# A change to a kernel

A Trainium2 kernel in raw Bass. Each change is traced through the code before it is run; then its result is given, and at the end why.

## The inputs

The reference program's inputs, by name, type and shape:

~~~text
x: float32 [12500, 96]
src: int32 [400000]
dst: int32 [400000]
edge_attr_16: float32 [400000, 16]
L0_gnn_W1: float32 [96, 96]
L0_gnn_att_src1: float32 [96]
L0_gnn_att_dst1: float32 [96]
L0_gnn_b1: float32 [96]
L0_gnn_W2: float32 [96, 96]
L0_gnn_att_src2: float32 [96]
L0_gnn_att_dst2: float32 [96]
L0_gnn_b2: float32 [96]
L0_gnn_gn_weight: float32 [96]
L0_gnn_gn_bias: float32 [96]
L0_gnn_gn_mean_scale: float32 [96]
~~~

## The kernel

This version passes the check below. Parts that the changes do not touch are left out, as marked.

~~~python
from contextlib import ExitStack
import concourse.bass as bass
from concourse import mybir
P = 128
C = 96
BLOCK = 125
BPW = 4
WIN = BLOCK * BPW
ROW = C + 3
SUMS = C + 2
STATE = C + 3
SLOPE_ATT = 0.2
# ... lines 13 to 17 left out
CT = 25
# ... lines 19 to 21 left out
W = 64
CE = CT * P
# ... lines 24 to 36 left out
HI = 50
KN = 2 * HI
CODE = JW * HI
SW = 32
# ... lines 41 to 44 left out
DW = 256
DB = 5
DCAP = DW * DB
DLOW = DCAP - 128
DMAX = DCAP + 64
# ... lines 50 to 54 left out
PAIRS = KN // 2
# ... lines 56 to 60 left out
I32 = mybir.dt.int32
BF16 = mybir.dt.bfloat16
U8 = mybir.dt.uint8
AX = mybir.AxisListType.X
# ... lines 65 to 67 left out
    def start(self, ins):
        ins.then_inc(self.sem, 1)
        self.n += 1
    def settle(self):
        self.eng.wait_ge(self.sem, self.turn + self.n)
    def link(self, ins):
        self.start(ins)
        self.settle()
# ... lines 76 to 82 left out
def gat_kernel(nc, x, src, dst, W1, as1, ad1, b1, W2, as2, ad2, b2, gn_w, gn_b, gn_ms, out):
    N = x.shape[0]
    E = src.shape[0]
    NW = N // WIN
    TILES = E // P
    NCH = TILES // CT
    NG = NCH * GROUPS
    assert N % WIN == 0 and E % P == 0 and x.shape[1] == C
    assert TILES % CT == 0 and NCH <= P
    FIRST_TAIL = HEAD_CHUNKS - 1
    TAIL_CHUNKS = NCH - FIRST_TAIL
# ... lines 94 to 96 left out
    assert NT <= COL_TILES and COL_TILES == COL_GROUPS * BLOCK and NB < NCH
    assert N == BLOCK * KN and BUILT >= HEAD_CHUNKS * CE and TAIL_CHUNKS >= RING + DB * BLOCK_TURNS
    def chunks_of(l):
        return NCH if l == 0 else TAIL_CHUNKS
    def first_of(l):
        return 0 if l == 0 else FIRST_TAIL
    with ExitStack() as ctx:
# ... lines 104 to 112 left out
        dst_pad = dram("dst_pad", [E + 2], I32)
        counts_d = dram("counts_d", [BLOCK, (DMAX + SW) * KN // 4])
        BXW = BPW * C
        acc = sb("acc", [P, N + W])
# ... lines 117 to 126 left out
        minus = sb("minus", [P, 2], I32)
# ... lines 128 to 137 left out
        first_i = sb("first_i", [P, NG], I32)
        first_f = sb("first_f", [P, NG])
        first_all = sb("first_all", [P, NG])
        viol = sb("viol", [P, 4])
        flag = sb("flag", [P, 1], I32)
        head_big = sb("head_big", [P, 1])
        flag_two = sb("flag_two", [P, 1], I32)
        head_viol = sb("head_viol", [1, 8])
        node_a = sb("node_a", [P, 2, KN])
# ... lines 147 to 149 left out
        offs = sb("offs", [1, RING, 16], I32)
        masked = sb("masked", [P, 3])
        t_int = sb("t_int", [P, RING, 4, P], I32)
# ... lines 153 to 159 left out
        arena = sb("arena", [P, 2 * CE])
        row_v, row_next = arena[:, 0:CE], arena[:, CE:2 * CE]
        fr = sb("fr", [P, 4])
        c_idx = sb("c_idx", [P, RING, CT], I32)
# ... lines 164 to 172 left out
        g_src = sb("g_src", [P, 1], I32)
        g_dst = sb("g_dst", [P, 1], I32)
        g_dstrow = sb("g_dstrow", [P, P], I32)
        g_sidx = sb("g_sidx", [P, 1], I32)
# ... lines 177 to 203 left out
        last_i = last_i.bitcast(I32)
        bins, oh_lo, oh_code, junk_b = parts(arena, 2 * SW * KN // 4, 2 * HALF * CODE // 2, 2 * HALF * CODE // 2, SW * KN // 4)
        bulk = parts(arena[:, 2 * SW * KN // 4:], *([COL_GROUPS * P] * 4))
        bulk_i = [bulk[k].bitcast(I32) for k in range(2)]
# ... lines 208 to 212 left out
        iota_wide_i = arena[:, 0:CODE].bitcast(I32)
        t_first, t_last, iota_wide, bases, carries = parts(spare, COL_TILES, COL_TILES, CODE, NB + 1, NB + 1)
        t_first, t_last, bases, carries = t_first.bitcast(I32), t_last.bitcast(I32), bases.bitcast(I32), carries.bitcast(I32)
# ... lines 216 to 223 left out
        counts = arena.bitcast(U8).rearrange("p (d k) -> p k d", k=KN)
# ... lines 225 to 247 left out
        pad_written firsts_in first_row first_spread check_in check_done centred square_used edges_done flag_psum flag_ready
        wt_psum wt_copied square_made var_ready std_ready acc_clear
# ... lines 250 to 252 left out
        prep_in prep_made turned idx_ready dl_ready expanded onehot_turned onehot_copied awin_split own_psum own_ready
        v_col v_turned local_ready ends_turned chains_ready chains_turned m_ready m_turned
        scored factor_ready scaled summed added
        tiles_in zero_filled flag_two_ready
# ... lines 257 to 273 left out
        def since(eng, sem_, value):
            if not isinstance(value, int) or value > 0:
                eng.wait_ge(s[sem_] if isinstance(sem_, str) else sem_, value)
# ... lines 277 to 297 left out
        def over_first(eng, turn, chain=None, per_round=0):
# ... lines 299 to 308 left out
            for c in range(rounds * RING, NCH):
# ... lines 310 to 338 left out
            with eng.Else():
                general(l)
        def window_starts(engine, c):
            _, starts = nc.values_load_multi_w_load_instructions(
                first_i[0:1, bass.ds(c * GROUPS, GROUPS)], engines=(engine,), min_val=0, max_val=N - 1,
                skip_runtime_bounds_check_because="the flag sends targets outside of the nodes and wider spans to the general path")
            return starts
        def of_window(ap, w):
            return ap[bass.ds(w * WIN, WIN), :].rearrange("(p b) c -> p b c", b=BPW)
        def cols(w):
            return bass.ds(w * WIN, WIN)
        x_loads = [(w, min(X_LOAD, NW - w)) for w in range(0, NW, X_LOAD)]
        block = ctx.enter_context(nc.Block())
        @block.sync
        def _(sp):
            def passed():
                sp.sem_inc(s["sp_passed"], 1)
            for k, (w, n) in enumerate(x_loads):
                sp.dma_start(big[0:BLOCK, w * BXW:(w + n) * BXW].rearrange("p (w c) -> p w c", c=BXW),
                             x[w * WIN:(w + n) * WIN, :].rearrange("(w p b) c -> p w (b c)", p=BLOCK, b=BPW)).then_inc(x_loaded[k], 16)
            def column(ap):
                return ap.rearrange("(c a) -> c a", a=1)
            for to, of in ((wraw[0:C, 0, :], W1), (wraw[0:C, 1, :], W2),
                           (avec[0:C, 0:1], column(as1)), (avec[0:C, 1:2], column(ad1)),
                           (avec[0:C, 2:3], column(as2)), (avec[0:C, 3:4], column(ad2)),
                           (gn[0:C, 0:1], column(b1)), (gn[0:C, 1:2], column(b2)),
                           (gn[0:C, 2:3], column(gn_w)), (gn[0:C, 3:4], column(gn_b)), (gn[0:C, 4:5], column(gn_ms))):
                sp.dma_start(to, of).then_inc(s["weights_in"], 16)
            by_tile = dst[0:BUILT].rearrange("(t a) -> a t", a=P)
            sp.dma_start(t_first[0:1, 0:NT], by_tile[0:1, :], allow_slow_non_contiguous=True).then_inc(s["tiles_in"], 16)
            sp.dma_start(t_last[0:1, 0:NT], by_tile[P - 1:P, :], allow_slow_non_contiguous=True).then_inc(s["tiles_in"], 16)
# ... lines 370 to 383 stand in the diff
                    sp.wait_ge(s["y_ready"], l * NW + w + 1)
                    passed()
                    sp.dma_start(y_d[l][:, cols(w)], Y[0:C, r, :]).then_inc(ring["y_written"][r], 16)
                    sp.wait_ge(s["tab_copied"], l * NW + w + 1)
                    passed()
                    sp.dma_start(of_window(table, w), tabs[0:BLOCK, r, :, :]).then_inc(ring["table_written"][r], 16)
                over(sp, NW, turn)
            def fast(l):
                count, base = chunks_of(l), first_of(l)
                def load_indices(i, r):
                    if not exists(count, i, r):
                        return
                    c = base + i * RING + r
                    q = l * NCH + i * RING + r
                    since(sp, "prep_made", q)
                    passed()
                    for k, (ap, shift) in enumerate(((src, 0), (dst_pad, 1), (dst_pad, 2), (dst_pad, 0))):
                        sp.dma_start(t_int[0:CT, r, k, :], ap[bass.ds(c * CE + shift, CE)].rearrange("(t p) -> t p", p=P)).then_inc(s["prep_in"], 16)
                def load_windows(i, r):
                    if not exists(count, i, r):
                        return
                    starts = window_starts(mybir.EngineType.SP, base + i * RING + r)
                    since(sp, "awin_split", l * NCH + i * RING + r + 1 - RING)
                    passed()
                    for k, first in enumerate(starts):
                        sp.dma_start(a_win[0:W, r, k, :], table[bass.ds(first, W), C + 1:ROW]).then_inc(ring["awin_in"][r], 16)
                def load_columns():
                    for k, ap in enumerate((src, dst)):
                        sp.dma_start(bulk_i[k][0:BLOCK, :].rearrange("p (g e) -> p g e", g=COL_GROUPS),
                                     ap[0:COL_TILES * P].rearrange("(g p e) -> p g e", p=BLOCK, e=P)).then_inc(s["cols_in"], 16)
                def flush(i, r):
                    if not exists(NB, i, r):
                        return
                    c = i * RING + r
                    sp.wait_ge(s["binned"], BT * (c + 1))
                    passed()
                    since(sp, "flushed", 16 * c)
                    passed()
                    _, (at,) = nc.values_load_multi_w_load_instructions(bases[0:1, bass.ds(c, 1)], engines=(mybir.EngineType.SP,), min_val=0, max_val=DMAX,
                        skip_runtime_bounds_check_because="the flag sends targets outside of the nodes and wider spans to the general path")
                    sp.dma_start(counts_d[:, bass.ds(at * (KN // 4), SW * KN // 4)], bins_w[0:BLOCK, r % 2, :]).then_inc(s["flushed"], 16)
                def load_head(b, u):
                    if u == 0:
                        sp.wait_ge(s["head_free"], b + 1)
                        passed()
                        sp.dma_start(arena[0:BLOCK, :], counts_d[:, bass.ds(b * (DW * KN // 4), DW * KN // 4)]).then_inc(s["counts_in"], 16)
                    first = H_PER_TURN * (u - HEAD_FIRST + 1)
                    for j in range(first, first + H_PER_TURN) if u > HEAD_FIRST - 2 else ():
                        if not 0 <= j < NW:
                            continue
                        if j >= HP:
                            sp.wait_ge(s["applied"], b * PAIRS + BPW // 2 * (j - HP + 1))
                        passed()
                        sp.dma_start(head_h[0:BLOCK, j % HP, :, :],
                                     table[0:N, :].rearrange("(p k) c -> p k c", k=KN)[:, j * BPW:(j + 1) * BPW, :]).then_inc(head_in[j % HP], 16)
                def turn(i, r, head=None):
                    load_indices(*step(i, r, 3))
                    load_windows(*step(i, r, 2))
                    if l == 0:
# ... lines 443 to 455 stand in the diff
                else:
                    sp.dma_start(node_a[0:BLOCK, 0, :], table[0:N, C + 1:C + 2].rearrange("(p k) c -> p (k c)", k=KN),
                                 allow_slow_non_contiguous=True).then_inc(s["node_in"], 16)
                    sp.dma_start(head_a[:, :, :], table[0:DCAP, C + 1:ROW].rearrange("(b p) c -> p b c", p=P),
                                 allow_slow_non_contiguous=True).then_inc(s["node_in"], 16)
                    over_tail(sp, turn)
            def general(l):
                all_landed(sp, "table_written", NW, l + 1)
                def make_state(w):
                    since(sp, g[l]["gi_written"], 16 * w)
                    passed()
                    sp.dma_start(g_init[0:BLOCK, :, :], of_window(table, w)).then_inc(g[l]["gi_in"], 16)
                    sp.wait_ge(g[l]["gi_ready"], w + 1)
                    passed()
                    sp.dma_start(of_window(state, w), g_init[0:BLOCK, :, :]).then_inc(g[l]["gi_written"], 16)
                make_state(0)
                with sp.Fori(1, NW) as w:
                    make_state(w)
                def tile(t):
                    since(sp, g[l]["e_scattered"], 16 * t)
                    passed()
                    sp.dma_start(g_src[:, :], src[bass.ds(t * P, P)].rearrange("(p a) -> p a", a=1)).then_inc(g[l]["e_src"], 16)
                    sp.dma_start(g_dst[:, :], dst[bass.ds(t * P, P)].rearrange("(p a) -> p a", a=1)).then_inc(g[l]["e_dst"], 16)
                    sp.dma_start(g_dstrow[:, :], dst[bass.ds(t * P, P)].rearrange("(a p) -> a p", a=1).to_broadcast([P, P])).then_inc(g[l]["e_dstrow"], 16)
                tile(0)
                with sp.Fori(1, TILES) as t:
                    tile(t)
                sp.wait_ge(g[l]["e_scattered"], 16 * TILES)
                def read_state(w):
                    since(sp, g[l]["gb_turned"], w)
                    passed()
                    sp.dma_start(g_init[0:BLOCK, :, :], of_window(state, w)).then_inc(g[l]["gb_in"], 16)
                read_state(0)
                with sp.Fori(1, NW) as w:
                    read_state(w)
                sp.wait_ge(g[l]["gb_copied"], NW)
            def load_inputs(l):
                all_landed(sp, "y_written", NW, l + 1)
                sp.wait_ge(s["edges_done"], l + 1)
                for row in range(2):
                    sp.dma_start(z_col[0:BLOCK, row, :], acc[C + row:C + row + 1, 0:N]).then_inc(s["z_moved"], 16)
                def load(i, r):
                    if not exists(NW, i, r):
                        return
                    w = i * RING + r
                    since(sp, "h_spread", l * NW + w + 1 - RING)
                    passed()
                    sp.dma_start(Y[0:C, r, :], y_d[l][:, cols(w)]).then_inc(ring["y_in"][r], 16)
                for r in range(RING):
                    load(0, r)
                sp.wait_ge(s["z_split"], l + 1)
                for k in range(PARTS):
# ... lines 508 to 517 stand in the diff
            load_inputs(0)
            store_windows(1)
            sp.wait_ge(s["flag_two_ready"], 1)
            unordered = sp.value_load(flag_two[0:1, 0:1], min_val=0, max_val=1)
            edges(sp, unordered, fast, general, 1)
            load_inputs(1)
            sp.wait_ge(s["gn_ready"], 2)
            def load_last(i, r):
                w = i * RING + r
                since(sp, "v_ready", w + 1 - RING)
                passed()
                sp.dma_start(res[0:C, r, :], y_d[0][:, cols(w)]).then_inc(ring["y_in"][r], 16)
                pi, pr = step(i, r, -RING)
                if exists(NW, pi, pr):
                    sp.wait_ge(ring["table_written"][pr], 16 * rounds_of(NW, 2, pi, pr))
                    passed()
                sp.dma_start(xout[0:BLOCK, r, :, :], of_window(x, w)).then_inc(ring["x_in"][r], 16)
            over(sp, NW, load_last)
        @block.gpsimd
        def _(pool):
            made = Chain(pool, s["own_pool"])
            made.link(pool.memset(ident[:, :], 0.0))
            made.link(pool.memset(ones[:, :], 1.0))
            made.link(pool.memset(zeros[:, :], 0.0))
            made.link(pool.memset(ones_b[:, :], 1.0))
            made.link(pool.affine_select(out=ident[:, :], in_=ident[:, :], compare_op=ALU.not_equal, fill=1.0, base=0,
                                         pattern=[[-1, P]], channel_multiplier=1))
            made.link(pool.affine_select(out=lower[:, :], in_=ones[:, :], compare_op=ALU.is_gt, fill=0.0, base=0,
                                         pattern=[[-1, P]], channel_multiplier=1))
            made.link(pool.memset(wext[:, :, :], 0.0))
            made.link(pool.memset(wext[C:C + 1, :, C:C + 1], 1.0))
            made.link(pool.memset(minus[:, :], -1))
# ... lines 550 to 555 left out
            pool.memset(acc[:, :], 0.0).then_inc(s["acc_clear"], 1)
            last_node = pool.to_reg(N - 1)
            def fast(l):
                def turn(i, r):
                    q = l * NCH + i * RING + r
# ... lines 561 to 595 left out
        def _(act):
            own = Chain(act, s["own_scalar"])
# ... lines 598 to 609 left out
            def fast(l):
                own = Chain(act, own_sems["scalar", "fast", l])
                count = chunks_of(l)
                def indices(i, r):
                    if not exists(count, i, r):
                        return
                    q = l * NCH + i * RING + r
                    act.wait_ge(s["turned"], q + 1)
                    own.link(act.activation(c_dl[:, r, :, :], psT[:, CT:3 * CT].rearrange("p (k t) -> p k t", k=2), ACT.Copy))
                    own.link(act.activation(chain_pen[0:1, r, :, :], psT[0:1, PENS:PENS + 2 * CT].rearrange("p (k t) -> p k t", k=2), ACT.Copy))
# ... lines 620 to 626 left out
                def own_scores(i, r, k):
                    if not exists(count, i, r):
                        return
                    q = l * NCH + i * RING + r
# ... lines 631 to 634 left out
                def clear(c, r):
                    since(act, "flushed", 16 * (c + 1))
                    since(act, "carried", c + 1)
                    act.activation(bins_w[0:BLOCK, r % 2, :], zeros[0:BLOCK, 0:1].to_broadcast([BLOCK, SW * KN // 4]), ACT.Copy).then_inc(s["bins_clear"], 1)
                def carry(i, r):
# ... lines 640 to 647 left out
                    act.activation(bins[0:BLOCK, r % 2, 0:KN], bins[0:BLOCK, 1 - r % 2, bass.ds(at * KN, KN)], ACT.Copy,
# ... lines 649 to 656 left out
                def no_edge(b, j):
                    act.wait_ge(s["counts_in"], 16 * (b + 1))
                    for h in range(2):
                        n = 2 * j + h
                        if n >= 2:
                            act.wait_ge(s["topped"], b * KN + 2 * (n - 1))
# ... lines 663 to 687 left out
                def turn(i, r, head=None):
                    q = l * NCH + i * RING + r
# ... lines 690 to 709 left out
                    own.link(act.activation(c_w[:, PAIR[r], :], c_s[:, 1, :], ACT.Exp))
# ... lines 711 to 717 left out
                if l == 0:
# ... lines 719 to 722 left out
                    over_first(act, turn, own, 3 * RING)
                else:
                    act.wait_ge(s["node_made"], 1)
                    over_tail(act, turn, own, 3 * RING)
                for k in range(GROUPS):
                    scale((count - 1) // RING, (count - 1) % RING, k)
            def general(l):
# ... lines 730 to 732 left out
                with act.Fori(0, NW) as w:
                    act.wait_ge(g[l]["gb_turned"], w + 1)
                    act.activation(acc[0:STATE - 1, cols(w)], psT[0:STATE - 1, 0:WIN], ACT.Copy).then_inc(g[l]["gb_copied"], 1)
            def finish(l):
                def bias(i, r):
# ... lines 738 to 741 left out
                    act.activation(acc[0:C, cols(w)], acc[0:C, cols(w)], ACT.Identity, bias=gn[0:C, l:l + 1],
# ... lines 743 to 750 left out
                def turn(i, r):
# ... lines 752 to 755 left out
                    act.activation(junk[0:C, PAIR[r], :], acc[0:C, cols(w)], ACT.Square, bias=stat[0:C, 8:9],
# ... lines 757 to 763 left out
                own.link(act.activation(stat[0:C, 8:9], win_sum[0:C, 0, 0:1], ACT.Copy, scale=-1.0 / WIN))
# ... lines 765 to 768 left out
            def affine(l, i, r):
                w = i * RING + r
                since(act, "y_ready" if l == 0 else "v_ready", (NW if l == 0 else 0) + w + 1 - RING)
                act.activation(lin[0:C, r, :], acc[0:C, cols(w)], ACT.Identity, bias=stat[0:C, 6:7], scale=stat[0:C, 5:6]).then_inc(s["lin_ready"], 1)
# ... lines 773 to 823 left out
        def _(pe):
# ... lines 825 to 841 left out
            def fast(l):
                count = chunks_of(l)
                def turn_indices(i, r):
                    if not exists(count, i, r):
                        return
                    q = l * NCH + i * RING + r
                    pe.wait_ge(s["prep_made"], q + 1)
# ... lines 849 to 855 left out
                def turn_onehot(i, r, k):
                    if not exists(count, i, r):
                        return
                    q = l * NCH + i * RING + r
# ... lines 860 to 865 left out
                def choose(i, r, k):
                    if not exists(count, i, r):
                        return
                    q = l * NCH + i * RING + r
# ... lines 870 to 882 left out
                def sum_windows(i, r, k):
                    if not exists(count, i, r):
                        return
                    q = l * NCH + i * RING + r
# ... lines 887 to 958 left out
                def turn(i, r, head=None):
                    q = l * NCH + i * RING + r
# ... lines 961 to 1055 left out
            pe.matmul(psE[0:1, 0:1], viol[0:NCH, 0:1], ones[0:NCH, 0:1], start=True, stop=True).then_inc(s["flag_psum"], 1)
# ... lines 1057 to 1059 left out
            finish(0)
            over(pe, NW, lambda i, r: project(1, i, r))
            pe.wait_ge(s["flag_two_ready"], 1)
            unordered = pe.value_load(flag_two[0:1, 0:1], min_val=0, max_val=1)
            edges(pe, unordered, fast, general, 1)
            finish(1)
            def last_turn(i, r):
                w = i * RING + r
                pe.wait_ge(s["v_ready"], w + 1)
                since(pe, "out_ready", w + 1 - 2)
                for b in range(BPW):
                    last = pe.transpose(bank_tab[PAIR[r]][0:BLOCK, b * C:(b + 1) * C], Y[0:C, r, b:WIN:BPW], ident[0:C, 0:C])
                last.then_inc(s["v_back"], 1)
            over(pe, NW, last_turn)
        @block.vector
        def _(dve):
            own = Chain(dve, s["own_vector"])
            link = own.link
            def split_in_parts(link, parts, whole, rest):
                link(dve.tensor_copy(parts[:, 0], whole))
                link(dve.tensor_tensor(rest, whole, parts[:, 0], ALU.subtract))
                link(dve.tensor_copy(parts[:, 1], rest))
                link(dve.tensor_tensor(parts[:, 2], rest, parts[:, 1], ALU.subtract))
            def fast(l):
                own = Chain(dve, own_sems["vector", "fast", l])
                link = own.link
                count, base = chunks_of(l), first_of(l)
                bld = Chain(dve, own_build)
                head_own = Chain(dve, own_head)
                def prepare(i, r):
                    if not exists(count, i, r):
# ... lines 1091 to 1097 stand in the diff
                    own.start(dve.tensor_copy(t_flt[0:CT, b, 0:2, :], t_int[0:CT, b, 0:2, :]))
                    link(dve.tensor_scalar(t_seg[0:CT, b, 0:2, :], t_flt[0:CT, b, 2:4, :], -BIG, None, ALU.mult))
                    to_end, to_start = t_seg[0:CT, b, 0, ::-1], t_seg[0:CT, b, 1, :]
                    own.start(dve.tensor_tensor_scan(t_seg[0:CT, b, 2, ::-1], to_end, to_end, 0.0, ALU.min, ALU.min))
                    link(dve.tensor_tensor_scan(t_seg[0:CT, b, 3, :], to_start, to_start, 0.0, ALU.min, ALU.min))
                    dve.sem_inc(s["prep_made"], 1)
                def localise(i, r):
                    if not exists(count, i, r):
                        return
                    c = base + i * RING + r
                    dve.wait_ge(s["idx_ready"], l * NCH + i * RING + r + 1)
                    by_group = c_dl[:, r, 0, :].rearrange("p (g t) -> p g t", g=GROUPS)
                    if l == 1 and isinstance(c, int) and c == FIRST_TAIL:
                        link(dve.tensor_scalar(c_s[:, 0, :], c_dl[:, r, 0, :], head_end, -OFF_CODE, ALU.is_lt, ALU.mult))
                        link(dve.tensor_tensor(c_dl[:, r, 0, :], c_dl[:, r, 0, :], c_s[:, 0, :], ALU.add))
                    dve.tensor_tensor(by_group, by_group, first_all[:, bass.ds(c * GROUPS, GROUPS)].unsqueeze(2).to_broadcast([P, GROUPS, GT]),
                                      ALU.subtract).then_inc(s["dl_ready"], 1)
                def expand(i, r):
                    if not exists(count, i, r):
                        return
                    q = l * NCH + i * RING + r
                    since(dve, "summed", q + 1 - RING)
                    dve.wait_ge(s["dl_ready"], q + 1)
                    dve.tensor_tensor(onehot[:, r, :, :], iota_bank.unsqueeze(1).to_broadcast([P, CT, W]),
                                      c_dl[:, r, 0, :].unsqueeze(2).to_broadcast([P, CT, W]), ALU.is_equal).then_inc(s["expanded"], 1)
                def split_windows(i, r):
                    if not exists(count, i, r):
                        return
                    dve.wait_ge(ring["awin_in"][r], 16 * GROUPS * rounds_of(NCH, l, i, r))
                    split_in_parts(link, a_parts[0:W, r, :, :, :].rearrange("p g s k -> p s g k"), a_win[0:W, r, :, :], a_rest[0:W, :, :])
                    dve.sem_inc(s["awin_split"], 1)
                def make_columns():
# ... lines 1130 to 1134 left out
                    bld.link(dve.tensor_scalar(d, a, 1.0 / KN, 0.5 / KN - 0.5, ALU.mult, ALU.add))
                    bld.link(dve.tensor_scalar(c, d, ROUND, None, ALU.add))
                    bld.link(dve.tensor_scalar(d, c, ROUND, None, ALU.subtract))
                    bld.link(dve.scalar_tensor_tensor(out=a, in0=d, scalar=-float(KN), in1=a, op0=ALU.mult, op1=ALU.add))
# ... lines 1139 to 1145 left out
                    bld.start(dve.tensor_reduce(masked[0:BLOCK, 2:3], c, AX, ALU.add))
# ... lines 1147 to 1183 left out
                def put(i, r, slot, at):
# ... lines 1185 to 1193 left out
                    place = bins[0:BLOCK, r % 2, bass.ds(at[slot] * KN, JW * KN)].rearrange("p (j n h) -> p j n h", n=2, h=HI)
                    new = bank_build[(BT * r + t) % 2][0:BLOCK, 0:2 * CODE].rearrange("p (n j h) -> p j n h", n=2, h=HI)
                    dve.tensor_tensor(place, new, place, ALU.add).then_inc(s["binned"], 1)
                def find_top(b, j):
                    for k in range(BPW * j, BPW * (j + 1)):
                        n = k // 2
                        dve.wait_ge(s["none_made"], b * KN + 2 * (n + 1))
                        if n > 0:
                            dve.wait_ge(s["topped"], b * KN + 2 * n)
# ... lines 1203 to 1208 left out
                def merge_top(b):
                    dve.wait_ge(s["topped"], b * KN + KN)
                    head_own.link(dve.tensor_copy(top[0:BLOCK, :], bank_top[:, 1, :]))
                    dve.tensor_tensor(top[0:BLOCK, :], bank_top[:, 0, :], top[0:BLOCK, :], ALU.min).then_inc(s["top_ready"], 1)
                def head_rows(b):
                    a_s, a_d = head_a[:, bass.ds(b * 2, 2), 0], head_a[:, bass.ds(b * 2, 2), 1]
                    dve.wait_ge(s["top_turned"], b + 1)
                    head_own.link(dve.tensor_reduce(mneg[:, :], head_turn, AX, ALU.min))
# ... lines 1217 to 1244 left out
                def head_work(head, at):
# ... lines 1246 to 1256 left out
                    if u == BLOCK_TURNS - 1 and at == 5:
                        dve.wait_ge(s["applied"], b * PAIRS + PAIRS)
                        place = acc[0:SUMS, bass.ds(b * DW, DW)]
                        head_own.link(dve.tensor_tensor(place, place, head_out[0:SUMS, :], ALU.add))
                        dve.sem_inc(s["head_free"], 1)
                def add_windows(i, r, starts):
                    if not exists(count, i, r):
                        return
                    q = l * NCH + i * RING + r
                    dve.wait_ge(s["summed"], q + 1)
                    for k, first in enumerate(starts):
                        if k == 0:
                            link(dve.tensor_tensor(acc[0:C + 1, bass.ds(first, 1)], acc[0:C + 1, bass.ds(first, 1)], bank_sum[PAIR[r]][0:C + 1, FACTOR:FACTOR + 1], ALU.mult))
                        link(dve.tensor_tensor(acc[0:SUMS, bass.ds(first, W)], acc[0:SUMS, bass.ds(first, W)],
                                               bank_sum[PAIR[r]][0:SUMS, k * W:(k + 1) * W], ALU.add))
                    dve.sem_inc(s["added"], 1)
                def turn(i, r, head=None):
                    q = l * NCH + i * RING + r
# ... lines 1275 to 1277 left out
                    dve.wait_ge(ring["gathered"][r], 16 * CT * rounds_of(NCH, l, i, r))
                    dve.wait_ge(s["own_psum"], (q + 1) * TURNS)
                    chosen = psT[:, 3 * CT:(3 + 2 * PARTS) * CT].rearrange("p (t s k) -> p t k s", s=PARTS, k=2)
                    link(dve.tensor_reduce(c_own[:, r, :, :], chosen, AX, ALU.add))
# ... lines 1282 to 1287 left out
                    own.start(dve.tensor_copy(fr[0:1, 0:1], chain[0:1, 1, CT:CT + 1]))
# ... lines 1289 to 1291 left out
                    own.start(dve.tensor_tensor_scan(chain[0:1, 0, CT - 1::-1], chain_pen[0:1, r, 0, ::-1], psH[0:1, HEAD + CT - 1:HEAD - 1:-1],
# ... lines 1293 to 1314 left out
                    own.start(dve.tensor_scalar(fr[0:1, 2:3], fr[0:1, 0:1], fr[0:1, 1:2], 0.0, ALU.subtract, ALU.min))
# ... lines 1316 to 1322 left out
                    own.start(dve.tensor_tensor(c_s[:, 0, :], c_q[:, 1, :], c_q[:, 2, :], ALU.subtract))
                    dve.tensor_tensor(c_s[:, 1, :], c_q[:, 0, :], c_q[:, 1, :], ALU.subtract)
                    own.settle()
# ... lines 1326 to 1333 left out
                            put(i, r, slot, at)
                    head_work(head, 4)
                    add_windows(*before, starts)
                    if l == 0:
                        for slot in range(5, BT):
                            put(i, r, slot, at)
                    head_work(head, 5)
                link(dve.memset(chain[0:1, 1, CT:CT + 1], -BIG))
                for r in range(2):
                    prepare(0, r)
                for r in range(2):
                    localise(0, r)
                all_landed(dve, "table_written", NW, l + 1)
                all_landed(dve, "y_written", NW, l + 1)
                link(dve.tensor_copy(iota_bank, iota[:, :]))
                if l == 0:
                    link(dve.tensor_copy(iota_code, iota_wide))
                    make_places()
                else:
                    dve.wait_ge(s["node_in"], 32)
                    link(dve.tensor_scalar(node_a[0:BLOCK, 1, :], node_a[0:BLOCK, 0, :], SLOPE_ATT, None, ALU.mult))
                    link(dve.memset(rmat[:, :, :], 0.0))
                    dve.sem_inc(s["node_made"], 1)
                    dve.sem_inc(s["head_free"], 1)
                for r in range(2):
                    expand(0, r)
                    split_windows(0, r)
                if l == 0:
                    link(dve.memset(seen[0:BLOCK, :, :], 0.0))
                    link(dve.memset(offs[0:1, 0, :], 0))
                    link(dve.tensor_copy(offs[0:1, 0, AT_PLACES + LATE:AT_PLACES + BT], t_first[0:1, 0:BT - LATE]))
# ... lines 1365 to 1370 stand in the diff
                add_windows(*last, window_starts(mybir.EngineType.DVE, base + count - 1))
                if l == 0:
                    dve.wait_ge(s["seen_ready"], NB)
                    link(dve.tensor_reduce(masked[0:BLOCK, 0:1], seen[0:BLOCK, 0, :], AX, ALU.add))
                    link(dve.tensor_reduce(masked[0:BLOCK, 1:2], seen[0:BLOCK, 1, :], AX, ALU.add))
                    link(dve.tensor_tensor(masked[0:BLOCK, 0:1], masked[0:BLOCK, 0:1], masked[0:BLOCK, 1:2], ALU.subtract))
                    link(dve.scalar_tensor_tensor(out=masked[0:BLOCK, 0:1], in0=masked[0:BLOCK, 2:3], scalar=1.0 / OFF_TILE, in1=masked[0:BLOCK, 0:1], op0=ALU.mult, op1=ALU.add))
                    dve.sem_inc(s["seen_summed"], 1)
                    dve.wait_ge(s["flag_psum"], 2)
                    link(dve.tensor_scalar(flag_two[0:1, :], psH[0:1, SEEN:SEEN + 1], float(COL_TILES * P), None, ALU.not_equal))
                dve.sem_inc(s["edges_done"], 1)
            def general(l):
                own = Chain(dve, own_sems["vector", "general", l])
                link = own.link
                def make_state(w):
                    dve.wait_ge(g[l]["gi_in"], 16 * w + 16)
                    link(dve.tensor_tensor(g_alph[0:BLOCK, :], g_init[0:BLOCK, :, C + 1], g_init[0:BLOCK, :, C + 2], ALU.add))
                    dve.scalar_tensor_tensor(out=g_init[0:BLOCK, :, C + 1], in0=g_alph[0:BLOCK, :], scalar=SLOPE_ATT, in1=g_alph[0:BLOCK, :],
                                             op0=ALU.mult, op1=ALU.max).then_inc(g[l]["gi_ready"], 1)
                make_state(0)
                with dve.Fori(1, NW) as w:
                    own.enter(w - 1, 1)
                    make_state(w)
                own.leave(NW - 1)
                def tile(t):
                    dve.wait_ge(g[l]["e_dst"], 16 * t + 16)
                    dve.wait_ge(g[l]["e_dstrow"], 16 * t + 16)
                    since(dve, g[l]["e_scattered"], 16 * t)
                    link(dve.tensor_copy(g_c[:, 0:1], g_dst[:, :]))
                    link(dve.tensor_copy(g_tmp[:, :], g_dstrow[:, :]))
                    link(dve.tensor_scalar(g_eq[:, :], g_tmp[:, :], g_c[:, 0:1], None, ALU.is_equal))
                    link(dve.tensor_tensor(g_tmp[:, :], g_eq[:, :], lower[:, :], ALU.mult))
                    link(dve.tensor_reduce(g_c[:, 1:2], g_tmp[:, :], AX, ALU.add))
# ... lines 1404 to 1412 left out
                    link(dve.tensor_reduce(g_c[:, 6:7], g_tmp[:, :], AX, ALU.max))
# ... lines 1414 to 1423 left out
                with dve.Fori(1, TILES) as t:
                    own.enter(t - 1, 12)
                    tile(t)
                own.leave(TILES - 1)
# ... lines 1428 to 1432 left out
            def finish(l):
                def add(i, r):
# ... lines 1435 to 1438 left out
                    dve.tensor_tensor(acc[0:C, cols(w)], acc[0:C, cols(w)], lin[0:C, r, :], ALU.add).then_inc(s["norm_ready"], 1)
                def turn(i, r):
# ... lines 1441 to 1445 left out
                    dve.tensor_tensor(acc[0:C, cols(w)], acc[0:C, cols(w)], bank_z[PAIR[r]][0:C, 0:WIN], ALU.mult).then_inc(s["both_made"], 1)
# ... lines 1447 to 1456 left out
                link(dve.tensor_reduce(stat[0:C, 0:1], win_sum[0:C, 0, :], AX, ALU.add))
                link(dve.tensor_reduce(stat[0:C, 2:3], win_sum[0:C, 1, :], AX, ALU.add))
# ... lines 1459 to 1471 left out
            def variance(k):
# ... lines 1473 to 1476 left out
                link(dve.tensor_reduce(xs[0:BLOCK, 0, blocks], squares[0:BLOCK, at:at + n * BXW].rearrange("p (b c) -> p b c", c=C), AX, ALU.add))
                dve.sem_inc(s["square_used"], 1)
            for k, (w, n) in enumerate(x_loads):
# ... lines 1480 to 1482 left out
                link(dve.tensor_reduce(xs[0:BLOCK, 3, blocks], xw, AX, ALU.add))
# ... lines 1484 to 1488 left out
            dve.tensor_scalar(xs[0:BLOCK, 1, :], xs[0:BLOCK, 0, :], 1.0 / C, EPS, ALU.mult, ALU.add).then_inc(s["var_ready"], 1)
            dve.wait_ge(s["std_ready"], 1)
            link(dve.reciprocal(xs[0:BLOCK, 3, :], xs[0:BLOCK, 2, :]))
            def first_turn(i, r):
                w = i * RING + r
                since(dve, "xt_done", w + 1 - RING)
                dve.scalar_tensor_tensor(out=xn[0:BLOCK, r, :, :], in0=big[0:BLOCK, bass.ds(w * BXW, BXW)].rearrange("p (b c) -> p b c", c=C), scalar=0.0,
                                         in1=xs[0:BLOCK, 3, bass.ds(w * BPW, BPW)].unsqueeze(2).to_broadcast([BLOCK, BPW, C]), op0=ALU.max, op1=ALU.mult).then_inc(s["xn_ready"], 1)
            over(dve, NW, first_turn)
            dve.wait_ge(s["tiles_in"], 32)
            ends = t_last[0:1, BT - 1:NT - 1:BT]
            own.start(dve.tensor_scalar(head_viol[0:1, 0:1], t_last[0:1, NT - 1:NT], float(DMAX), None, ALU.is_gt))
            own.start(dve.tensor_scalar(head_viol[0:1, 1:2], t_last[0:1, NT - BT - 1:NT - BT], float(DLOW - SW), None, ALU.is_lt))
            own.start(dve.tensor_scalar(head_viol[0:1, 2:3], t_first[0:1, BT - 1:BT], float(SW - JW), None, ALU.is_gt))
            own.start(dve.tensor_tensor(viol_row[0:1, 0:NT], t_last[0:1, 0:NT], t_first[0:1, 0:NT], ALU.subtract))
            link(dve.tensor_tensor(viol_row[0:1, NT:NT + NB - 1], t_first[0:1, 2 * BT - 1:NT:BT], ends, ALU.subtract))
            own.start(dve.tensor_scalar(viol_row[0:1, 0:NT], viol_row[0:1, 0:NT], float(JW), None, ALU.is_ge))
            link(dve.tensor_scalar(viol_row[0:1, NT:NT + NB - 1], viol_row[0:1, NT:NT + NB - 1], float(SW - JW), None, ALU.is_gt))
            own.start(dve.tensor_reduce(head_viol[0:1, 3:4], viol_row[0:1, 0:NT + NB - 1], AX, ALU.add))
            dve.wait_ge(s["firsts_in"], 32)
            dve.tensor_copy(last_f[0:1, :], last_i[0:1, :])
            link(dve.tensor_copy(first_f[0:1, :], first_i[0:1, :]))
            own.start(dve.tensor_scalar(head_viol[0:1, 6:7], first_f[0:1, 0:1], 0.0, None, ALU.is_lt))
            link(dve.tensor_scalar(head_viol[0:1, 7:8], last_f[0:1, NG - 1:NG], float(N - 1), None, ALU.is_gt))
            dve.sem_inc(s["first_row"], 1)
            at_end, at_tail = first_f[0:1, HEAD_CHUNKS * GROUPS:HEAD_CHUNKS * GROUPS + 1], first_f[0:1, FIRST_TAIL * GROUPS:FIRST_TAIL * GROUPS + 1]
            own.start(dve.tensor_scalar(head_viol[0:1, 4:5], at_end, float(DCAP), None, ALU.is_gt))
            link(dve.tensor_tensor(head_viol[0:1, 5:6], at_tail, at_end, ALU.is_ge))
            link(dve.tensor_tensor(last_f[0:1, :], last_f[0:1, :], first_f[0:1, :], ALU.subtract))
            link(dve.tensor_scalar(last_f[0:1, :], last_f[0:1, :], float(W), None, ALU.is_ge))
# ... lines 1519 to 1527 stand in the diff
            own.start(dve.tensor_scalar(flag[0:1, :], viol[0:1, 2:3], 0.5, None, ALU.is_ge))
            link(dve.tensor_scalar(flag_two[0:1, :], viol[0:1, 2:3], 0.5, None, ALU.is_ge))
            dve.sem_inc(s["flag_ready"], 1)
            dve.wait_ge(s["first_spread"], 1)
            for at in range(0, NG, 512):
                width = min(512, NG - at)
# ... lines 1534 to 1540 stand in the diff
            finish(0)
            def second_turn(i, r):
                w = i * RING + r
                dve.wait_ge(s["lin_ready"], w + 1)
                d = RING
                if exists(NW, *step(i, r, -d)):
                    dve.wait_ge(s["projected"], NW + w + 1 - d)
                    pi, pr = step(i, r, -d)
                    dve.wait_ge(ring["y_written"][pr], 16 * rounds_of(NW, 1, pi, pr))
                dve.scalar_tensor_tensor(out=Y[0:C, r, :], in0=lin[0:C, r, :], scalar=SLOPE_ACT, in1=lin[0:C, r, :],
                                         op0=ALU.mult, op1=ALU.max).then_inc(s["y_ready"], 1)
                dve.tensor_scalar(acc[0:SUMS, cols(w)], ident[0:SUMS, 0:1].to_broadcast([SUMS, WIN]), 0.0, None, ALU.mult)
            over(dve, NW, second_turn)
            unordered = dve.value_load(flag_two[0:1, 0:1], min_val=0, max_val=1)
            edges(dve, unordered, fast, general, 1)
            finish(1)
            def last_turn(i, r):
                w = i * RING + r
                dve.wait_ge(s["lin_ready"], w + NW + 1)
                dve.wait_ge(ring["y_in"][r], 16 * rounds_of(NW, 2, i, r))
                link(dve.tensor_tensor(res[0:C, r, :], lin[0:C, r, :], res[0:C, r, :], ALU.add))
                since(dve, "v_back", w + 1 - RING)
                dve.scalar_tensor_tensor(out=Y[0:C, r, :], in0=res[0:C, r, :], scalar=SLOPE_ACT, in1=res[0:C, r, :],
                                         op0=ALU.mult, op1=ALU.max).then_inc(s["v_ready"], 1)
                add_x(*step(i, r, -1))
            def add_x(i, r):
                if not exists(NW, i, r):
                    return
                dve.wait_ge(s["v_back"], i * RING + r + 1)
                dve.wait_ge(ring["x_in"][r], 16 * rounds_of(NW, 0, i, r))
                dve.tensor_tensor(xout[0:BLOCK, r, :, :], bank_tab[PAIR[r]][0:BLOCK, 0:BXW].rearrange("p (b c) -> p b c", b=BPW),
                                  xout[0:BLOCK, r, :, :], ALU.add).then_inc(s["out_ready"], 1)
            over(dve, NW, last_turn, own, RING)
            add_x((NW - 1) // RING, (NW - 1) % RING)
_INS = ["x", "src", "dst", "L0_gnn_W1", "L0_gnn_att_src1", "L0_gnn_att_dst1", "L0_gnn_b1", "L0_gnn_W2", "L0_gnn_att_src2",
# ... lines 1576 to 1591 left out
~~~

## The check

Each version is built for the chip and then run in the instruction-level simulator with its race detector on. The run must end, and the outputs must be finite and agree with the reference within bounds. A version can fail by a data race, a semaphore race, a deadlock, NaN or inf, wrong values, a read of memory that it has not written, or a refusal by the build. The simulator fills memory that was never written with NaN and refuses most reads of bytes that still belong to an earlier tile.

## Change 1, to the kernel above

~~~diff
--- before.py
+++ after.py
@@ -370,14 +370,12 @@
             by_group = dst.rearrange("(g a) -> a g", a=GT * P)
             sp.dma_start(first_i[0:1, :], by_group[0:1, :], allow_slow_non_contiguous=True).then_inc(s["firsts_in"], 16)
             sp.dma_start(last_i[0:1, :], by_group[GT * P - 1:GT * P, :], allow_slow_non_contiguous=True).then_inc(s["firsts_in"], 16)
+            sp.dma_start(row_v[0:NCH, :].bitcast(I32), dst.rearrange("(c e) -> c e", e=CE)).then_inc(s["check_in"], 16)
+            sp.dma_start(row_next[0:NCH - 1, 0:1].bitcast(I32), dst[CE:E].rearrange("(c e) -> c e", e=CE)[:, 0:1],
+                         allow_slow_non_contiguous=True).then_inc(s["check_in"], 16)
+            sp.dma_start(row_next[NCH - 1:NCH, 0:1].bitcast(I32), dst[E - 1:E].rearrange("(p a) -> p a", p=1)).then_inc(s["check_in"], 16)
             sp.wait_ge(s["consts_made"], 1)
-            sp.dma_start(dst_pad[1:E + 1].rearrange("(p a) -> p a", p=P), dst.rearrange("(p a) -> p a", p=P)).then_inc(s["pad_written"], 16)
-            sp.dma_start(dst_pad[0:1].rearrange("(p a) -> p a", p=1), minus[0:1, 0:1]).then_inc(s["pad_written"], 16)
-            sp.dma_start(dst_pad[E + 1:E + 2].rearrange("(p a) -> p a", p=1), minus[0:1, 1:2]).then_inc(s["pad_written"], 16)
             sp.dma_start(table[N:N + W, :], zeros[0:W, 0:ROW]).then_inc(s["pad_written"], 16)
-            sp.wait_ge(s["pad_written"], 64)
-            sp.dma_start(row_v[0:NCH, :].bitcast(I32), dst_pad[0:E].rearrange("(c e) -> c e", e=CE)).then_inc(s["check_in"], 16)
-            sp.dma_start(row_next[0:NCH, :].bitcast(I32), dst_pad[1:E + 1].rearrange("(c e) -> c e", e=CE)).then_inc(s["check_in"], 16)
             def store_windows(l):
                 def turn(i, r):
                     w = i * RING + r
@@ -443,13 +441,36 @@
                         flush(*step(i, r, -1))
                     elif head:
                         load_head(*head)
+                def load_first(c):
+                    sp.dma_start(t_int[0:CT, c, 0, :], src[c * CE:(c + 1) * CE].rearrange("(t p) -> t p", p=P)).then_inc(s["prep_in"], 16)
+                    for k in (1, 2):
+                        sp.dma_start(t_int[0:CT, c, k, :], dst[c * CE + k - 1:(c + 1) * CE + k - 1].rearrange("(t p) -> t p", p=P)).then_inc(s["prep_in"], 16)
+                    if c > 0:
+                        sp.dma_start(t_int[0:CT, c, 3, :], dst[c * CE - 1:(c + 1) * CE - 1].rearrange("(t p) -> t p", p=P)).then_inc(s["prep_in"], 16)
+                    else:
+                        sp.dma_start(t_int[1:CT, 0, 3, :], dst[P - 1:CE - 1].rearrange("(t p) -> t p", p=P)).then_inc(s["prep_in"], 16)
+                        sp.dma_start(t_int[0:1, 0, 3, 1:P], dst[0:P - 1].rearrange("(t p) -> t p", t=1)).then_inc(s["prep_in"], 16)
+                        sp.dma_start(t_int[0:1, 0, 3, 0:1], minus[0:1, 0:1]).then_inc(s["prep_in"], 16)
                 for c in range(3):
-                    load_indices(0, c)
+                    if l == 0:
+                        load_first(c)
+                    else:
+                        load_indices(0, c)
                 if l == 0:
                     load_columns()
                 all_landed(sp, "table_written", NW, l + 1)
+                if l == 0:
+                    sp.wait_ge(s["pad_written"], 16)
                 for c in range(2):
                     load_windows(0, c)
+                if l == 0:
+                    sp.dma_start(dst_pad[1:E + 1].rearrange("(p a) -> p a", p=P), dst.rearrange("(p a) -> p a", p=P)).then_inc(s["pad_written"], 16)
+                    sp.dma_start(dst_pad[0:1].rearrange("(p a) -> p a", p=1), minus[0:1, 0:1]).then_inc(s["pad_written"], 16)
+                    sp.dma_start(dst_pad[E + 1:E + 2].rearrange("(p a) -> p a", p=1), minus[0:1, 1:2]).then_inc(s["pad_written"], 16)
+                    sp.wait_ge(s["acc_clear"], 1)
+                    sp.dma_start(counts_d[:, DLOW * KN // 4:DCAP * KN // 4], acc[0:BLOCK, 0:(DCAP - DLOW) * KN // 4]).then_inc(s["zero_filled"], 16)
+                    sp.wait_ge(s["pad_written"], 64)
+                    sp.wait_ge(s["zero_filled"], 16)
                 if l == 0:
                     over_first(sp, turn)
                     sp.wait_ge(s["flushed"], 16 * NB)
@@ -508,10 +529,7 @@
                     for z in range(2):
                         sp.dma_start(z_rows[k:k + 1, z, :], z_parts[0:BLOCK, k, z, :]).then_inc(s["z_back"], 16)
                 over(sp, NW, lambda i, r: load(*step(i, r, RING)))
-            sp.wait_ge(s["acc_clear"], 1)
-            sp.dma_start(counts_d[:, DLOW * KN // 4:DCAP * KN // 4], acc[0:BLOCK, 0:(DCAP - DLOW) * KN // 4]).then_inc(s["zero_filled"], 16)
             store_windows(0)
-            sp.wait_ge(s["zero_filled"], 16)
             sp.wait_ge(s["flag_ready"], 1)
             unordered = sp.value_load(flag[0:1, 0:1], min_val=0, max_val=1)
             edges(sp, unordered, fast, general, 0)
@@ -1091,7 +1109,7 @@
                         return
                     q = l * NCH + i * RING + r
                     b = r
-                    dve.wait_ge(s["prep_in"], 64 * (q + 1))
+                    dve.wait_ge(s["prep_in"], 64 * (q + 1) + 32)
                     since(dve, "turned", q + 1 - RING)
                     at = t_int[0:CT, b, 1:2, :].to_broadcast([CT, 2, P])
                     link(dve.tensor_tensor(t_flt[0:CT, b, 2:4, :], at, t_int[0:CT, b, 2:4, :], ALU.not_equal))
@@ -1365,6 +1383,7 @@
                     make_columns()
                 last = (count - 1) // RING, (count - 1) % RING
                 if l == 0:
+                    dve.wait_ge(s["zero_filled"], 16)
                     over_first(dve, turn, own, 32 * RING)
                 else:
                     over_tail(dve, turn, own, 31 * RING, head_own, 14)
@@ -1519,9 +1538,10 @@
             link(dve.tensor_reduce(viol[0:1, 1:2], last_f[0:1, :], AX, ALU.add))
             link(dve.tensor_reduce(viol[0:1, 3:4], head_viol[0:1, 0:8], AX, ALU.add))
             link(dve.tensor_tensor(viol[0:1, 1:2], viol[0:1, 1:2], viol[0:1, 3:4], ALU.add))
-            dve.wait_ge(s["check_in"], 32)
-            link(dve.tensor_tensor(row_v[0:NCH, :], row_v[0:NCH, :].bitcast(I32), row_next[0:NCH, :].bitcast(I32), ALU.is_gt))
-            link(dve.tensor_reduce(viol[0:NCH, 0:1], row_v[0:NCH, :], AX, ALU.add))
+            dve.wait_ge(s["check_in"], 48)
+            own.start(dve.tensor_tensor(row_next[0:NCH, 1:CE], row_v[0:NCH, 0:CE - 1].bitcast(I32), row_v[0:NCH, 1:CE].bitcast(I32), ALU.is_gt))
+            link(dve.tensor_tensor(row_next[0:NCH, 0:1], row_v[0:NCH, CE - 1:CE].bitcast(I32), row_next[0:NCH, 0:1].bitcast(I32), ALU.is_gt))
+            link(dve.tensor_reduce(viol[0:NCH, 0:1], row_next[0:NCH, :], AX, ALU.add))
             dve.sem_inc(s["check_done"], 1)
             dve.wait_ge(s["flag_psum"], 1)
             link(dve.tensor_tensor(viol[0:1, 2:3], psE[0:1, 0:1], viol[0:1, 1:2], ALU.add))
@@ -1534,7 +1554,6 @@
                 link(dve.tensor_copy(first_all[:, at:at + width], [psD, psZ][at // 512][:, 0:width]))
             link(dve.memset(head_big[:, :], BIG))
             dve.wait_ge(s["acc_clear"], 1)
-            dve.wait_ge(s["zero_filled"], 16)
             unordered = dve.value_load(flag[0:1, 0:1], min_val=0, max_val=1)
             edges(dve, unordered, fast, general, 0)
             dve.sem_inc(s["flag_two_ready"], 1)
~~~

### Trace

1. The diff, hunk by hunk.
- SP setup: `row_v` and `row_next` (both in `arena`) are loaded from `dst` ahead of `sp.wait_ge(s["consts_made"], 1)`. `check_in` gets three increments of 16. The three `dst_pad` writes leave this place, and only the `table[N:N + W]` write stays.
- SP `fast`: `load_first(c)` fills `t_int` slots 0, 1, 2 directly from `src`, `dst` and `minus`, counting on `prep_in`. The `dst_pad` writes and the `counts_d` zero fill move behind `load_windows`, with waits on `pad_written` 16 and 64, `acc_clear` and `zero_filled`.
- SP body: the old zero fill and its wait go.
- DVE `prepare`: the threshold becomes `64 * (q + 1) + 32`.
- DVE `fast(0)`: a `zero_filled` wait is added before `over_first`.
- DVE check: `check_in` becomes 48, and the comparison uses `row_v` shifted against itself, with results in `row_next`.
- DVE setup: the old `zero_filled` wait goes.

2. `check_in` count and values. Three DMAs give 48, all awaited, so no partial count is used. Row c of `row_v` holds `dst[c*3200 : (c+1)*3200]`. Column 0 of `row_next` holds the first target of the next chunk for rows 0 to NCH-2. Row NCH-1 gets `dst[E-1]`, compared with itself, which gives 0. Columns 1 to 3199 of `row_next` receive the 3199 inner comparisons. The `own.start` and the following `link` write disjoint columns, and the settle inside `link` covers both before the reduction. All 3200 columns are written before `tensor_reduce`. The arithmetic holds.

3. Does anything order the new `row_v` load against the other names of those bytes? `row_v` is `arena[:, 0:CE]`, and the load writes partitions 0 to NCH-1, columns 0 to 3199. The kernel also has `iota_wide_i = arena[:, 0:CODE].bitcast(I32)`, which starts at the same column. It is the integer scratch for `iota_wide`, which lives in `spare` and which `fast(0)` copies into `iota_code`. Pool builds its constants in a chain whose end, lines 550 to 555, is left out. The instruction that fills the scratch is not printed.

In the passing code SP waited for `consts_made` and then for `pad_written` before `row_v` was loaded, so a constant build through arena was finished first. Now SP has passed no wait at all when it issues the load: every line before it in `@block.sync` is a DMA start. A Pool write of the scratch, or its conversion read, is therefore unordered with the DMA. Waiting on `check_in` later orders DVE only, and does nothing for Pool. The two sides overlap from partition 0, column 0. Unless the scratch is filled at some unrelated later point, this is a write against a write, or a write against a read, with nothing between.

4. Contents of `load_first`. Chunk 0: src, k=1, k=2, then three pieces for slot 3 (rows 1 to 24, row 0 columns 1 to 127, and element 0 from `minus`). That is six DMAs, 96. Chunks 1 and 2: four each, 64. Shifts: `dst_pad[c*CE+1]` is `dst[c*CE]`, shift 2 is `dst[c*CE+1]`, and shift 0 is `dst[c*CE-1]`. All match. `minus` is read after `consts_made`. Totals are 96, 160, 224 and then +64 each, matching `64*(q+1)+32`, also for layer 1 with q starting at NCH.

5. Can the wait of chunk 0 be met by other increments? The old `load_indices` had `since(sp, "prep_made", q)`: chunk 1 was issued only after chunk 0 was prepared. `load_first` has no wait, so 14 DMAs are in flight on one semaphore. DVE waits for 96 at q = 0. Five of chunk 0's DMAs plus one of chunk 1's also give 96. The Trainium skill says completion is not FIFO per issuing engine and that two in-flight DMAs sharing a semaphore let a wait pass early. So `t_int[..., 0, 3, :]` can be read before it lands. This is a second fault, visible in the printed lines. For q = 1 the threshold 160 has the same weakness against chunk 2, while 224 covers everything.

6. `pad_written`. The table pad gives 16. SP waits for 16 before issuing the three `dst_pad` writes, then for 64, so each wait has a single source set. `load_indices` for chunk 3 first runs inside `over_first`, after 64, so `dst_pad` is written by then. Layer 1 reads it later still.

7. Zero fill and deadlock. SP waits for `acc_clear`, which Pool raises in its setup. DVE reaches its `zero_filled` wait after preparing, localising and splitting chunks 0 and 1, whose loads SP issued before that block. No cycle appears. `acc` is first changed by `add_windows` inside `over_first`, after the fill has read it. `flush` is issued by SP after its own `zero_filled` wait, so `counts_d` is ordered.

8. Weighing. Values, counts and waits line up. Two ordering faults remain. The arena load ahead of `consts_made` would be met at the start of the kernel, while Pool builds its constants. The shared `prep_in` is met only after the flag and inside `fast(0)`. The first rests on an unprinted writer, but that alias must be filled somewhere, and the removed wait is what separated an early writer from the load. The forecast is a data race on `arena`, with the `prep_in` semaphore race as the next most likely first report.

Verdict before the run: it fails with a data race (chance of passing: 13 in 100).

### Result

The version failed with a data race.

~~~text
RaceCondition: Single-core race (core 0)
WRITE(arena) without proper synchronization with prior op READ(arena) which is Pool instruction #16, but this WRITE is only synchronized with Pool instructions through #4. The current op is SDMA packets on HWDGE queue of SP (qSPDynamicHW) engines 0,1,2,3,4 (#20 on engine 0).
Prior Instruction I-3602 :  PL TensorCopy wait:S[own_pool]>=10 out=[dt.float32@big_set+11900:[[12500, 128], [1, 250]]] in=[dt.int32@arena_set:[[6400, 128], [1, 250]]]  update:S[own_pool]++1
Current Instruction I-72 :  SP DMACopy out=[dt.int32@arena_set:[[6400, 125], [1, 3200]]] in=[dt.int32@in_dst_dram_set:[[3200, 125], [1, 3200]]] queue=qSPDynamicHW mode=Copy oob_is_err=True cce_op=AluOpType.bypass single_packet=False ant_dge_precooked=True  update:S[check_in]+=16
~~~

## Trying a fix

Step 3 found it: Pool #16, TensorCopy I-3602, reads 250 int32 columns (`CODE`) of `arena` while I-72 loads `row_v`, ordered only through Pool #4. The `consts_made` wait must precede the load. Step 5's shared `prep_in` needs `load_indices`' per-chunk `prep_made` wait.

~~~diff
--- before.py
+++ after.py
@@ -371,9 +371,9 @@
             sp.dma_start(first_i[0:1, :], by_group[0:1, :], allow_slow_non_contiguous=True).then_inc(s["firsts_in"], 16)
             sp.dma_start(last_i[0:1, :], by_group[GT * P - 1:GT * P, :], allow_slow_non_contiguous=True).then_inc(s["firsts_in"], 16)
+            sp.wait_ge(s["consts_made"], 1)
             sp.dma_start(row_v[0:NCH, :].bitcast(I32), dst.rearrange("(c e) -> c e", e=CE)).then_inc(s["check_in"], 16)
             sp.dma_start(row_next[0:NCH - 1, 0:1].bitcast(I32), dst[CE:E].rearrange("(c e) -> c e", e=CE)[:, 0:1],
                          allow_slow_non_contiguous=True).then_inc(s["check_in"], 16)
             sp.dma_start(row_next[NCH - 1:NCH, 0:1].bitcast(I32), dst[E - 1:E].rearrange("(p a) -> p a", p=1)).then_inc(s["check_in"], 16)
-            sp.wait_ge(s["consts_made"], 1)
             sp.dma_start(table[N:N + W, :], zeros[0:W, 0:ROW]).then_inc(s["pad_written"], 16)
             def store_windows(l):
@@ -443,4 +443,6 @@
                         load_head(*head)
                 def load_first(c):
+                    since(sp, "prep_made", c)
+                    passed()
                     sp.dma_start(t_int[0:CT, c, 0, :], src[c * CE:(c + 1) * CE].rearrange("(t p) -> t p", p=P)).then_inc(s["prep_in"], 16)
                     for k in (1, 2):
~~~

The old load stood behind the same `consts_made` wait and passed, so moving the wait should close the arena race. Chunk 1 now issues after DVE's wait for 96 and chunk 2 after 160. `prepare(0, 0)` and `prepare(0, 1)` need nothing later from SP, so no cycle appears. The remaining risk is a hidden fault in the moved `dst_pad` or `counts_d` writes, or an unprinted user of `pad_written`. Chance of passing: 82 in 100.

The patched version passed the check.

The run confirms both hunks together; neither was tested alone, nor was the patched version run on a chip. The patch cures the ordering. It gives up issuing the three `check_in` loads before `consts_made`, and chunks 1 and 2 ahead of the preparation of the chunk before. The direct loads from `dst` stay. That `consts_made` rises after the copy rests on left-out lines.

## Why change 1 failed

The deciding rule comes from the message: a DMA write needs synchronization with another engine's earlier read of the same bytes. The unchanged kernel met it, because this load stood behind `consts_made` and the wait on `pad_written`.

A chip can be harmed. The Trainium skill's big-picture page calls unsynchronized concurrent access to the same memory a real hazard. Targets landing before the copy reads would replace the iota values, likely those of `iota_wide`. How often that happens was not run.

The trace in hindsight. The forecast was right. Step 3 decided it. The Pool instruction stands in left-out lines, so the step inferred it; the message confirms a read of 250 columns.

Recounted: `check_in` is 3 × 16 = 48; `prep_in` is 96, 160 and 224, from 6 + 4 + 4 = 14 DMAs.

The failing run stopped at `arena`, so it does not settle the `prep_in` doubt of step 5. The lines bear the doubt out: chunk 1's increments were ordered neither after DVE's wait for 96 nor after the increments which that wait counted. In the patched version `since(sp, "prep_made", c)` issues chunk 1 after the wait for 96 and chunk 2 after the wait for 160. The passing run supports steps 2, 4, 6 and 7 in the simulator only.

To carry over. When a DMA into a shared arena is moved ahead of a wait, list every other name of those columns and check that the start-up writes and reads under those names are still ordered before it. When loads that share one semaphore are issued in advance and are waited for group by group, check that the increments of each later group are ordered after the wait for the group before, or after the increments which that wait counts.
